# A change to a kernel

A Trainium2 kernel in raw Bass for eight cores. Each change is traced through the code before it is run; then its result is given, and at the end why.

## The inputs

The reference program's inputs, by name, type and shape, before any split over the cores:

~~~text
x: float32 [32, 128, 160]
ctx_2048: float32 [32, 128, 256]
L0_xattn_a1_wq: float32 [160, 1280]
L0_xattn_a1_wk: float32 [160, 1280]
L0_xattn_a1_wv: float32 [160, 1280]
L0_xattn_a1_wo: float32 [1280, 160]
L0_xattn_a1_bo: float32 [160]
L0_xattn_a2_wq: float32 [160, 1280]
L0_xattn_a2_wk: float32 [256, 1280]
L0_xattn_a2_wv: float32 [256, 1280]
L0_xattn_a2_wo: float32 [1280, 160]
L0_xattn_a2_bo: float32 [160]
L0_xattn_ff_w1: float32 [160, 1280]
L0_xattn_ff_b1: float32 [1280]
L0_xattn_ff_w2: float32 [640, 160]
L0_xattn_ff_b2: float32 [160]
L0_xattn_ln1_g: float32 [160]
L0_xattn_ln1_b: float32 [160]
L0_xattn_ln2_g: float32 [160]
L0_xattn_ln2_b: float32 [160]
L0_xattn_ln3_g: float32 [160]
L0_xattn_ln3_b: float32 [160]
L1_xattn_Wq: float32 [160, 160]
L1_xattn_Wk: float32 [160, 256]
L1_xattn_Wv: float32 [160, 256]
L1_xattn_Wk_ip: float32 [160, 256]
L1_xattn_Wv_ip: float32 [160, 256]
L1_xattn_Wo: float32 [160, 160]
L1_xattn_bo: float32 [160]
~~~

## The kernel

This version passes the check below. Parts that the changes do not touch are left out, as marked.

~~~python
from contextlib import ExitStack
import concourse.bass as bass
from concourse import mybir
F32 = mybir.dt.float32
F32R = mybir.dt.float32r
ACT = mybir.ActivationFunctionType
ALU = mybir.AluOpType
AX = mybir.AxisListType
CORES = 8
P = 128
B, N, C = 32 // CORES, 128, 160
T = B * N
CR = C - P
CTX = 256
KC = CTX // P
HEADS, DH = 20, 64
INNER = HEADS * DH
PAIRS = HEADS // 2
FF = 4 * C
FT = FF // P
EPS = 1e-5
SCALE = float(DH) ** -0.5
VCH = 512
VCHUNKS = -(-INNER // VCH)
H1, D1 = 20, 8
TEXT = 77
IP = N - TEXT
SCALE1 = float(D1) ** -0.5
QH = 32 // D1
Q1 = H1 // QH
W1 = B * Q1
SEGS = [(0, TEXT), (TEXT, N)]
GROUP_W = 2
OGROUPS = -(-Q1 // GROUP_W)
LAG_T, LAG_O = 3, 4
STEPS = PAIRS + LAG_O
UNITS = 2 * PAIRS
CTX_AT = 3
K_AHEAD = 2
V_LATE = {(0, 1): (0, 0), (0, 2): (0, 1), (0, 4): (1, 0), (0, 5): (1, 1), (0, 7): (2, 0), (0, 8): (2, 1), (1, 8): (2, 0), (1, 9): (2, 1)}
FILL_AT = STEPS - 2
KV_AT = {PAIRS + 2: 0, PAIRS + 3: 1}
WARM_UP = 30
LAG1_T, LAG1_V = 2, 4
QGROUP = VCH // P
GROUPS = W1 // QGROUP
KBD_SLOTS = 8
QUERY_AT = {4: 2, 6: 3}
K_STACKS = 2
HALF = INNER // 2
SLOTS = 8
# ... lines 52 to 61 left out
CHUNKS = weight_chunks()
EARLY = 12
LAYER_1 = 18
CONST_AT = 26
DVE_EARLY = 2
DVE_LOWS = range(14, 16)
POOL_FIRST = 14
CHUNKS_A_STEP = 2
T_BY_DVE = {(0, 1, 0)} | {(1, p, 0) for p in range(PAIRS)}
POOL_SKIPS = ((0, 0), (0, 6))
SPLIT_LATER = (2, 8)
HT = T // 2
KEYS_AT = {(0, FT - 2): (2,), (0, FT - 1): (3,), (1, 0): (4,)}
PARTS = [(0, 0, B), (1, 0, B), (2, 0, B // 2), (2, B // 2, B)]
def bank_tiles(projection, own):
    tiles = [(projection, 0, 0)]
    for a in range(2):
        for s in range(STEPS):
            if s < PAIRS and (a, s) != (0, 0) and (projection == "q" or a == 0 or s >= K_AHEAD):
                tiles.append((projection, a, s))
            if projection == "k" and a == 0 and PAIRS <= s < PAIRS + K_AHEAD:
                tiles.append(("k", 1, s - PAIRS))
            if (a, s) in V_LATE:
                tiles.append(("v", a, *V_LATE[a, s]))
        if a == 0:
            tiles += [("v", 1, c, j) for c in range(2) for j in range(2)]
    tiles += [("kv", b) for b in range(0 if projection == "q" else 1, B, 2)]
    tiles += [(own, h, t) for h in range(2) for t in range(FT)]
    return tiles
def places(tiles):
    return {t: i for i, t in enumerate(tiles)}
A_AT, B_AT = places(bank_tiles("q", "gate")), places(bank_tiles("k", "value"))
def v_slot(a, c):
    return (a + c) % 2
def build(nc, x_d, ctx_d, weights_d, rests_d, wo1, wo2, w2, b1_cols, rows, l1_kv, l1_wq, l1_wo, ident_d, mask_d, spread_d, out_d):
    es = ExitStack()
    with es:
        def sb(name, shape, dt=F32):
            return es.enter_context(nc.sbuf_tensor(name, shape, dt))
        def sem(name):
            return es.enter_context(nc.semaphore(name))
# ... lines 103 to 109 left out
        staging = sb("staging", [P, SLOTS * HALF])
# ... lines 111 to 114 left out
        row = sb("row", [P, 10, C])
        b1c = sb("b1c", [P, 2 * FT])
        ident = sb("ident", [P, P])
        mask = sb("mask", [P, QH + 2 + Q1 * 32])
        spread = sb("spread", [P, OGROUPS, P])
        minus_half, eps_t = sb("minus_half", [P, B]), sb("eps_t", [P, B])
        warm = sb("warm", [P, 2])
        zero = warm[:, 0:1]
        head_mask, seg_mask, sum_cols = mask[:, 0:QH], mask[:, QH:QH + 2], mask[:, QH + 2:QH + 2 + Q1 * 32]
        xc = sb("xc", [P, B, C])
        xb = sb("xb", [P, B, C])
        n_hi = sb("n_hi", [P, T], F32R)
# ... lines 127 to 131 left out
        V = sb("V", [P, 2, B, VCH])
        prob = sb("prob", [P, 2, 2, T])
        pT = sb("pT", [P, 2, T])
# ... lines 135 to 141 left out
        vz = sb("vz", [P, B * CTX + CTX])
        ctx_raw = vz[:, 0:B * CTX].rearrange("p (b d) -> p b d", b=B)
        EXT = C + 2 * CR
        n_ext = prob[:, :, :, :].rearrange("p a h n -> p (a h n)")[:, 0:B * EXT].rearrange("p (b c) -> p b c", b=B)
        v_flat = V[:, :, :, :].rearrange("p a b n -> p (a b n)")
# ... lines 147 to 153 left out
        UNIT = Q1 * P
        kv_raw = [t[:, :, :].rearrange("p k n -> p (k n)")[:, UNIT:UNIT + 2 * C] for t in (qT, kT)]
# ... lines 156 to 162 left out
        c_text, c_ip = (staging[:, i * KC * T:(i + 1) * KC * T].rearrange("p (k b n) -> p k b n", k=KC, b=B) for i in range(2))
        kT1 = staging[:, 2 * KC * T:2 * KC * T + W1 * N]
        wo3_at = 2 * KC * T + W1 * N
        wo3 = staging[:, wo3_at:wo3_at + OGROUPS * C].rearrange("p (k n) -> p k n", n=C)
        vx = [vz[:, i * H1 * 32:(i + 1) * H1 * 32] for i in range(2)]
        kbd = [split[name][i][:, k * T:(k + 1) * T] for name in ("k1", "v1") for i in range(2) for k in range(2)]
        qT1 = c_all[:, :, :, :].rearrange("p s k n -> p (s k) n")
        prob1 = prob[:, :, :, :].rearrange("p a h (q n) -> p (a h) q n", q=QH)
        wq_main = strB[:, 0:C]
        assert 2 * T + UNIT <= 2 * KC * T
        xT = staging[:, 0:T]
        xTr = staging[0:CR, T:2 * T]
        oT1 = v_flat[:, 0:2 * OGROUPS * N].rearrange("p (b k n) -> p b k n", b=2, k=OGROUPS)
        rden1 = v_flat[:, 2 * OGROUPS * N:2 * OGROUPS * N + N]
        o_raw = v_flat[:, 2 * OGROUPS * N + N:2 * OGROUPS * N + N + OGROUPS * N]
        pA, pB, pS0, pS1, pT_, pO, pY0, pY1 = (es.enter_context(nc.psum_tensor(n, [P, 512], F32)) for n in
                                               ("pA", "pB", "pS0", "pS1", "pT_", "pO", "pY0", "pY1"))
        pS = [pS0, pS1]
# ... lines 181 to 184 left out
        pT1 = [pT_, pY0]
        qT_at = [pY0 if j < 2 else pB for j in range(GROUPS)]
        y1 = pA[:, 0:C]
        o1 = [bank[:, 0:OGROUPS * N] for bank in (pO, pY1)]
        sums1 = [bank[:, OGROUPS * N:OGROUPS * N + N] for bank in (pO, pY1)]
        r1 = pA[:, 0:OGROUPS * N]
        r1_last = [bank[:, 0:N] for bank in (pB, pT_, pY0)]
        def yout(b):
            return pY[b // 2][:, (b % 2) * C:(b % 2) * C + C]
        ident_in, ln1_in, rows_in, const_in, ctx_in, wA_in, wB_in, kv1_in, stored = (
# ... lines 195 to 210 left out
            sem(n) for n in ("xT_full", "xT_done", "khi_done", "k_split", "kT_full", "kT1_done", "kbd_done", "v1_done"))
        q_full, qhi_done, q_split, qT_full, qT1_done = (
            sem(n) for n in ("q_full", "qhi_done", "q_split", "qT_full", "qT1_done"))
        s1_full, mx1_done, sub1_done, e1_done, t1_full, t1_done, av1_full, r1_done, r1_full, o_copied, o1_done, vx_zero = (
            sem(n) for n in ("s1_full", "mx1_done", "sub1_done", "e1_done", "t1_full", "t1_done", "av1_full", "r1_done",
                             "r1_full", "o_copied", "o1_done", "vx_zero"))
        y1_full, x3_done, wo3_in = sem("y1_full"), sem("x3_done"), sem("wo3_in")
        block = es.enter_context(nc.Block())
        def slot(i):
            name, part, c0, c1 = CHUNKS[i]
            k = i % SLOTS
            return staging[0:3 * CR if part == "rest" else P, k * HALF:k * HALF + c1 - c0]
# ... lines 223 to 235 left out
        def _(sp_eng):
            def load(i):
                name, part, c0, c1 = CHUNKS[i]
                if i >= SLOTS:
                    sp_eng.wait_ge(lo_done[i % SLOTS], i // SLOTS)
                if part == "rest":
                    source = rests_d[name][:, c0:c1]
                else:
                    k0 = 0 if part == "main" else part * P
                    source = weights_d[name][k0:k0 + P, c0:c1]
                sp_eng.dma_start(slot(i), source).then_inc(stage_in[i % SLOTS], 16)
            for i in range(2):
                sp_eng.dma_start(xc[:, 2 * i:2 * i + 2, :],
                                 x_d[2 * i:2 * i + 2].rearrange("b p c -> p b c")).then_inc(x_in[i], 16)
            sp_eng.wait_ge(x_in[0], 16)
            for i in range(EARLY):
                load(i)
            sp_eng.dma_start(ctx_raw, ctx_d.rearrange("b p d -> p b d")).then_inc(ctx_in, 16)
            for i in range(EARLY, LAYER_1):
                load(i)
            sp_eng.dma_start(wo[0][:, :, :], wo1.rearrange("(t p) n -> p t n", p=P)).then_inc(wA_in, 16)
            sp_eng.dma_start(row[:, 2:10, :], rows[2:10].unsqueeze(0).broadcast_to([P, 8, C])).then_inc(rows_in, 16)
            for i in range(LAYER_1, len(CHUNKS)):
                load(i)
                if i == CONST_AT:
                    sp_eng.dma_start(mask[:, :], mask_d).then_inc(const_in, 16)
                    sp_eng.dma_start(spread[:, :, :], spread_d).then_inc(const_in, 16)
                    sp_eng.dma_start(b1c[:, :], b1_cols).then_inc(const_in, 16)
                    sp_eng.dma_start(kv_w1[:, :], l1_kv[1]).then_inc(kv1_in, 16)
                if CHUNKS[i][0] == "k2" and i + 1 < len(CHUNKS) and CHUNKS[i + 1][0] == "v2":
                    sp_eng.dma_start(wo[1][:, :, :], wo2.rearrange("(t p) n -> p t n", p=P)).then_inc(wB_in, 16)
            sp_eng.wait_ge(y_full, 1)
            sp_eng.dma_start(wo[0][:, 0:FT, :], w2.rearrange("(t p) n -> p t n", p=P)).then_inc(wA_in, 16)
            sp_eng.dma_start(kv_w0, l1_kv[0]).then_inc(wA_in, 16)
            for k in range(SLOTS):
                sp_eng.wait_ge(lo_done[k], len(range(k, len(CHUNKS), SLOTS)))
            sp_eng.dma_start(wo3, l1_wo.rearrange("k p n -> p k n")).then_inc(wo3_in, 16)
            sp_eng.wait_ge(y_full, 2)
            sp_eng.dma_start(wq_main, l1_wq[0:P]).then_inc(wB_in, 16)
            sp_eng.dma_start(rest1[:, :], l1_wq[P:C]).then_inc(wB_in, 16)
            for b in range(B):
                sp_eng.wait_ge(x3_done, b + 1)
                sp_eng.dma_start(out_d[b], xc[:, b, :]).then_inc(stored, 16)
            sp_eng.wait_ge(stored, 16 * B)
        @block.gpsimd
        def _(pool):
# ... lines 282 to 285 left out
            def low(i):
                pool.wait_ge(hi_done[i % SLOTS], i // SLOTS + 1)
                rest = CHUNKS[i][1] == "rest"
                if rest:
                    pool.wait_ge(lo_done[(i - 1) % SLOTS], (i - 1) // SLOTS + 1)
                lo, values, hi = lo_operands(i)
                pool.tensor_tensor(lo, values, hi, ALU.subtract).then_inc(lo_done[i % SLOTS], 1)
                if rest:
                    pool.wait_ge(lo_done[i % SLOTS], i // SLOTS + 1)
            def root(k):
                n, b0, b1 = PARTS[k]
                pool.wait_ge(mv_ready, B * n + b1)
                pool.tensor_tensor(rstd[:, 0, b0:b1], mv[:, b0:b1, 1], eps_t[:, b0:b1], ALU.add).then_inc(var_eps, 1)
                pool.wait_ge(var_eps, k + 1)
                pool.tensor_tensor(rstd[:, 1, b0:b1], rstd[:, 0, b0:b1], minus_half[:, b0:b1], ALU.pow).then_inc(rstd_ready, 1)
            def residual(f):
                if f == 0:
                    pool.wait_ge(rows_in, 16)
                    for arrived in x_in:
                        pool.wait_ge(arrived, 16)
                else:
                    pool.wait_ge(x_done, f + 1 if f == 3 else f)
                pool.tensor_tensor(xb[:, :, :], xc[:, :, :],
                                   row[:, 6 + f, :].unsqueeze(1).broadcast_to([P, B, C]), ALU.add).then_inc(xb_ready, 1)
# ... lines 310 to 315 left out
            def context_parts(kc):
                if kc == 0:
                    for k in range(SLOTS):
                        pool.wait_ge(lo_done[k], len(range(k, len(CHUNKS), SLOTS)))
                    pool.wait_ge(c_ready, 1)
                for c, (s0, s1), (z0, z1) in ((c_text, SEGS[0], SEGS[1]), (c_ip, SEGS[1], SEGS[0])):
                    pool.tensor_tensor(
                        c[:, kc, :, s0:s1],
                        c_hi[:, kc, :].bitcast(F32).rearrange("p (b n) -> p b n", b=B)[:, :, s0:s1],
                        c_lo[:, kc, :].bitcast(F32).rearrange("p (b n) -> p b n", b=B)[:, :, s0:s1], ALU.add)
                    pool.memset(c[:, kc, :, z0:z1], 0.0).then_inc(cm_ready, 1)
# ... lines 327 to 331 left out
            for a in range(2):
                for p in range(PAIRS):
# ... lines 334 to 340 left out
                        context_parts(p - 4)
                    if (a, p) == (1, 7):
                        pool.wait_ge(cT_full, KC)
                        pool.memset(vz[:, :], 0.0).then_inc(vx_zero, 1)
                if a == 0:
                    residual(1)
                    root(1)
            def key_halves(b):
# ... lines 349 to 356 left out
                pool.tensor_tensor(stack[:, :, 0:4:2, :].bitcast(F32R), k,
                                   zero.unsqueeze(2).unsqueeze(3).broadcast_to([P, Q1, 2, 32]), ALU.add).then_inc(khi_done, 1)
                pool.wait_ge(khi_done, b + 1)
                pool.tensor_tensor(stack[:, :, 1:4:2, :], k, stack[:, :, 0:4:2, :], ALU.subtract).then_inc(k_split, 1)
            def value_parts(b):
                pool.wait_ge(vx_zero, 1)
                if b >= 2:
                    pool.wait_ge(av1_full, Q1 * (b - 1))
                for first in range(GROUP_W):
                    count = len(range(first, Q1, GROUP_W))
                    v = kv_raw[b][:, C:2 * C].rearrange("p (g h d) -> p g h d", h=QH, d=D1)[:, first::GROUP_W]
                    for sg in range(2):
                        to = vx[b % 2].rearrange("p (g h r) -> p g h r", h=QH, r=32)[:, first::GROUP_W]
                        r0 = (2 * first + sg) * D1
                        last = pool.tensor_tensor(to[:, :, :, r0:r0 + D1], v,
                                                  seg_mask[:, sg:sg + 1].unsqueeze(2).unsqueeze(3).broadcast_to([P, count, QH, D1]),
                                                  ALU.mult)
                last.then_inc(v1_done, 1)
            def block_keys(w):
                pool.wait_ge(kT1_done, w // QGROUP + 1)
                if w >= KBD_SLOTS:
                    pool.wait_ge(s1_full, w - KBD_SLOTS + 1)
                pool.tensor_tensor(kbd[w % KBD_SLOTS].rearrange("p (h n) -> p h n", h=QH),
                                   kT1[:, w * N:(w + 1) * N].unsqueeze(1).broadcast_to([P, QH, N]),
                                   head_mask.unsqueeze(2).broadcast_to([P, QH, N]), ALU.mult).then_inc(kbd_done, 1)
            for b in range(K_STACKS):
                key_halves(b)
            for k in range(2, 4):
                root(k)
            residual(2)
            for b in range(K_STACKS, B):
                key_halves(b)
            pool.wait_ge(const_in, 16 * 3)
            for w in range(KBD_SLOTS):
                block_keys(w)
                if w == 1:
                    value_parts(0)
            value_parts(1)
            residual(3)
            for w in range(KBD_SLOTS, W1):
                block_keys(w)
                if w in (Q1 + LAG1_V + KBD_SLOTS - 1, W1 - 1):
                    value_parts(2 if w < W1 - 1 else 3)
        @block.scalar
        def _(act):
            def high(i):
                act.wait_ge(stage_in[i % SLOTS], 16 * (i // SLOTS + 1))
                nc.scalar.activation(hi_part(i), slot(i), ACT.Copy).then_inc(hi_done[i % SLOTS], 1)
            def norm_halves(k):
                n, b0, b1 = PARTS[k]
                t = slice(b0 * N, b1 * N)
                act.wait_ge(nT_full, 2 * k + 1)
                nc.scalar.activation(n_hi[:, t], norm_banks[k][0][:, t], ACT.Copy).then_inc(nhi_done, 1)
                act.wait_ge(nT_full, 2 * k + 2)
# ... lines 411 to 488 left out
            def key_copy(j):
                act.wait_ge(kT_full, j + 1)
                nc.scalar.activation(kT1[:, j * T:(j + 1) * T], pS[j % 2][:, :], ACT.Copy).then_inc(kT1_done, 1)
            nc.scalar.activation(warm[:, 1:2], warm[:, 0:1], ACT.Gelu)
            def gate(h, t):
                k = h * FT + t
                act.wait_ge(a_full, A_AT["gate", h, t] + 1)
                if k == 0:
                    act.wait_ge(const_in, 16 * 3)
                if k >= 2:
                    act.wait_ge(b_done, B_AT["value", (k - 2) // FT, (k - 2) % FT] + 1)
                nc.scalar.activation(gl[:, k % 2, 0:HT], pA[:, 0:HT], ACT.Gelu, bias=b1c[:, FT + t:FT + t + 1]).then_inc(a_done, 1)
                for j in KEYS_AT.get((h, t), ()):
                    key_copy(j)
            def input_copies(i):
                act.wait_ge(xT_full, i + 1)
                t = slice(i * HT, (i + 1) * HT)
                nc.scalar.activation(xT[:, t], x_banks[i][:, 0:HT], ACT.Copy)
                nc.scalar.activation(xTr[:, t], x_banks[i][0:CR, HT:T], ACT.Copy).then_inc(xT_done, 1)
            def query_copy(j):
                act.wait_ge(qT_full, j + 1)
                if j >= 4:
                    act.wait_ge(s1_full, QGROUP * (j - 3))
                nc.scalar.activation(qT1[:, j % 4, :], qT_at[j][:, :], ACT.Copy).then_inc(qT1_done, 1)
# ... lines 513 to 532 left out
                if t == 2:
                    query_copy(0)
            nc.scalar.activation(warm[:, 1:2], warm[:, 0:1], ACT.Exp)
            for s in range(W1 + LAG1_V + 2):
                w = s - LAG1_T
                if 0 <= w < W1:
                    act.wait_ge(t1_full, w + 1)
                    if w >= 2:
                        act.wait_ge(av1_full, w - 1)
                    nc.scalar.activation(pT[:, w % 2, :], pT1[w % 2][:, :], ACT.Copy).then_inc(t1_done, 1)
                w = s
                if w < W1:
                    act.wait_ge(sub1_done, w + 1)
                    nc.scalar.activation(prob1[:, w % 4, :, :], prob1[:, w % 4, :, :], ACT.Exp).then_inc(e1_done, 1)
                if s == 1:
                    input_copies(1)
# ... lines 549 to 551 left out
                if s < W1 and s % QGROUP == 1 and s // QGROUP + 1 < GROUPS:
                    query_copy(s // QGROUP + 1)
                b, at = divmod(s - (Q1 - 1) - LAG1_V - 1, Q1)
                if at == 0 and 0 <= b < B:
                    act.wait_ge(r1_done, b + 1)
                    if b >= 1:
                        act.wait_ge(o1_done, b)
                    nc.scalar.activation(o_raw, o1[b % 2], ACT.Copy).then_inc(o_copied, 1)
        @block.tensor
        def _(pe):
            def mm(out, l, r, start, stop):
                return nc.tensor.matmul(out, l, r, start=start, stop=stop, skip_group_check=True)
            waited = set()
            def weights_ready(name, cols):
                for i, (n, _, c0, c1) in enumerate(CHUNKS):
                    if n == name and c0 < cols.stop and cols.start < c1 and i not in waited:
                        waited.add(i)
                        pe.wait_ge(lo_done[i % SLOTS], i // SLOTS + 1)
            def terms(name, cols, toks, by_token):
# ... lines 571 to 783 left out
            def window_scores(w):
                pe.wait_ge(kbd_done, w + 1)
                pe.wait_ge(qT1_done, w // QGROUP + 1)
                if w < 2:
                    pe.wait_ge(q_split, w + 1)
                else:
                    pe.wait_ge(sub1_done, w - 1)
                mm(pS[w % 2][:, :], qT1[:, w // QGROUP % 4, w % QGROUP * N:(w % QGROUP + 1) * N], kbd[w % KBD_SLOTS],
                   True, True).then_inc(s1_full, 1)
# ... lines 793 to 813 left out
                        window_scores(w)
                if t == 4:
                    query_transposes(1)
            for s in range(W1 + LAG1_V + 3):
                if 2 <= s < W1:
                    window_scores(s)
                if 1 < s < W1 and s % QGROUP == 1 and s // QGROUP + 1 < GROUPS:
# ... lines 821 to 829 left out
                if 0 <= w < W1:
# ... lines 831 to 833 left out
                    if w >= 2:
                        pe.wait_ge(t1_done, w - 1)
                    for h in range(QH):
                        last = nc.tensor.transpose(pT1[w % 2][:, h * N:(h + 1) * N], prob1[:, w % 4, h, :], ident[:, :])
                    last.then_inc(t1_full, 1)
                w = s - LAG1_V
                if 0 <= w < W1:
                    b, g = divmod(w, Q1)
                    k, first = divmod(g, GROUP_W)
                    pe.wait_ge(t1_done, w + 1)
                    pe.wait_ge(v1_done, b + 1)
                    if g == 0:
                        if b >= 2:
                            pe.wait_ge(o1_done, b - 1)
                        if b == 1:
                            pe.wait_ge(q_split, B)
                    for h in range(QH):
                        z = (g * QH + h) * 32
                        mm(o1[b % 2][32 * h:32 * h + 32, k * N:(k + 1) * N], vx[b % 2][:, z:z + 32],
                           pT[:, w % 2, h * N:(h + 1) * N], g == 0, first == GROUP_W - 1)
                    for h in range(QH):
                        last = mm(sums1[b % 2][32 * h:32 * h + 32, :], sum_cols[:, g * 32:g * 32 + 32],
                                  pT[:, w % 2, h * N:(h + 1) * N], False, g == Q1 - 1)
                    last.then_inc(av1_full, 1)
                b, at = divmod(s - (Q1 - 1) - LAG1_V - 1, Q1)
                if at == 0 and 0 <= b < B:
                    pe.wait_ge(r1_done, b + 1)
                    if b >= 1:
                        pe.wait_ge(x3_done, b)
                    for k in range(OGROUPS):
                        if b == B - 1:
                            mm(r1_last[k], spread[:, k, :], rden1, True, True).then_inc(r1_full, 1)
                        else:
                            last = mm(r1[:, k * N:(k + 1) * N], spread[:, k, :], rden1, True, True)
                    if b < B - 1:
                        last.then_inc(r1_full, 1)
                b, at = divmod(s - (Q1 - 1) - LAG1_V - 3, Q1)
                if at == 0 and 0 <= b < B:
                    if b == 0:
                        pe.wait_ge(wo3_in, 16)
                    for k in range(OGROUPS):
                        pe.wait_ge(o1_done, b + 1 + (k if b == B - 1 else 0))
                        last = mm(y1, oT1[:, b % 2, k, :], wo3[:, k, :], k == 0, k == OGROUPS - 1)
                    last.then_inc(y1_full, 1)
        @block.vector
        def _(dve):
            def low(i):
                dve.wait_ge(hi_done[i % SLOTS], i // SLOTS + 1)
                lo, raw, hi = lo_operands(i)
                nc.vector.tensor_tensor(lo, raw, hi, ALU.subtract).then_inc(lo_done[i % SLOTS], 1)
            def high(i):
                dve.wait_ge(stage_in[i % SLOTS], 16 * (i // SLOTS + 1))
                if CHUNKS[i][0] == "w1" and CHUNKS[i - 1][0] != "w1":
                    dve.wait_ge(a_full, A_AT["q", 0, PAIRS - 1] + 1)
                nc.vector.tensor_copy(hi_part(i), slot(i)).then_inc(hi_done[i % SLOTS], 1)
# ... lines 889 to 1025 left out
            def hidden(h, t):
                k = h * FT + t
                dve.wait_ge(b_full, B_AT["value", h, t] + 1)
                dve.wait_ge(a_done, A_AT["gate", h, t] + 1)
                nc.vector.scalar_tensor_tensor(out=hT[:, t, h * HT:(h + 1) * HT], in0=pB[:, 0:HT], scalar=b1c[:, t:t + 1],
                                               in1=gl[:, k % 2, 0:HT], op0=ALU.add, op1=ALU.mult).then_inc(b_done, 1)
            def query_lows(b):
                dve.wait_ge(qhi_done, 2 * (b // 2) + 2 if b >= 2 else b + 1)
                q = q_at[b].rearrange("p (g d) -> p g d", g=Q1).unsqueeze(2).broadcast_to([P, Q1, 2, 32])
                stack = q_stack[b]
                nc.vector.tensor_tensor(stack[:, :, 2:4, :], q, stack[:, :, 0:2, :], ALU.subtract).then_inc(q_split, 1)
            def shift(w):
# ... lines 1038 to 1040 left out
                for sg, (s0, s1) in enumerate(SEGS):
                    nc.vector.tensor_reduce(top[:, sg, :], sc[:, :, s0:s1], AX.X, ALU.max, negate=True).then_inc(mx1_done, 1)
                if w >= 4:
                    dve.wait_ge(t1_full, w - 3)
                for sg, (s0, s1) in enumerate(SEGS):
                    dve.wait_ge(mx1_done, 2 * w + sg + 1)
                    last = nc.vector.tensor_tensor(prob1[:, w % 4, :, s0:s1], sc[:, :, s0:s1],
                                                   top[:, sg, :].unsqueeze(2).broadcast_to([P, QH, s1 - s0]), ALU.add)
                last.then_inc(sub1_done, 1)
            def sums_inverted(b):
                dve.wait_ge(av1_full, Q1 * (b + 1))
                if b >= 1:
                    dve.wait_ge(r1_full, b)
                nc.vector.reciprocal(rden1, sums1[b % 2]).then_inc(r1_done, 1)
            def attended(b):
                dve.wait_ge(o_copied, b + 1)
                if b >= 2:
                    dve.wait_ge(y1_full, b - 1)
                if b < B - 1:
                    dve.wait_ge(r1_full, b + 1)
                    nc.vector.tensor_tensor(oT1[:, b % 2, :, :].rearrange("p k n -> p (k n)"), o_raw, r1,
                                            ALU.mult).then_inc(o1_done, 1)
                else:
                    for k in range(OGROUPS):
                        dve.wait_ge(r1_full, b + 1 + k)
                        nc.vector.tensor_tensor(oT1[:, b % 2, k, :], o_raw[:, k * N:(k + 1) * N], r1_last[k],
                                                ALU.mult).then_inc(o1_done, 1)
            def result(b):
                dve.wait_ge(xb_ready, 4)
                dve.wait_ge(y1_full, b + 1)
                nc.vector.tensor_tensor(xc[:, b, :], y1, xb[:, b, :], ALU.add).then_inc(x3_done, 1)
            dve.wait_ge(const_in, 16 * 3)
            for t in range(FT):
                hidden(0, t)
                if t == 0:
# ... lines 1076 to 1086 left out
            for s in range(W1 + LAG1_V + 4):
                if 2 <= s < W1:
                    shift(s)
                if s in QUERY_AT:
                    query_lows(QUERY_AT[s])
                b, at = divmod(s - (Q1 - 1) - LAG1_V, Q1)
                if at == 0 and 0 <= b < B:
                    sums_inverted(b)
                b, at = divmod(s - (Q1 - 1) - LAG1_V - 2, Q1)
                if at == 0 and 0 <= b < B:
                    attended(b)
                b, at = divmod(s - (Q1 - 1) - LAG1_V - 4, Q1)
                if at == 0 and 0 <= b < B:
                    result(b)
def kernel(**inputs):
    import numpy as np
    import concourse.bacc as bacc
    from concourse.bass_utils import run_bass_kernel_spmd as run
    def f(name):
        return np.asarray(inputs[name])
# ... lines 1107 to 1114 left out
    rows = ["L0_xattn_ln1_g", "L0_xattn_ln1_b", "L0_xattn_ln2_g", "L0_xattn_ln2_b", "L0_xattn_ln3_g", "L0_xattn_ln3_b",
            "L0_xattn_a1_bo", "L0_xattn_a2_bo", "L0_xattn_ff_b2", "L1_xattn_bo"]
    a["rows"] = np.stack([f(r) for r in rows])
    kv = [np.concatenate([f(f"L1_xattn_Wk{s}").T, f(f"L1_xattn_Wv{s}").T], axis=1).reshape(KC, P, 2 * C) for s in ("", "_ip")]
    a["l1_kv"] = np.concatenate(kv, axis=2)
    a["l1_wq"] = f("L1_xattn_Wq").T
    heads_wo = f("L1_xattn_Wo").T.reshape(Q1, QH, D1, C)
    wo3 = np.zeros((OGROUPS, QH, GROUP_W, 2, D1, C), np.float32)
    for g in range(Q1):
        wo3[g // GROUP_W, :, g % GROUP_W] = heads_wo[g][:, None]
    a["l1_wo"] = wo3.reshape(OGROUPS, P, C)
    heads = np.arange(P)[:, None] % 32 // D1 == np.arange(QH)[None, :]
    text = np.arange(P)[:, None] < TEXT
    sums = np.zeros((P, Q1, 32), bool)
    sums[:, 0, 2 * Q1:] = True
    spread = np.zeros((QH, 32, OGROUPS, QH, GROUP_W, 2, D1), np.float32)
    for g in range(Q1):
        for sg in range(2):
            sums[:, g, 2 * g + sg] = (text if sg == 0 else ~text)[:, 0]
            for h in range(QH):
                spread[h, 2 * g + sg, g // GROUP_W, h, g % GROUP_W, sg] = 1.0
    a["mask"] = np.concatenate([heads, text, ~text, sums.reshape(P, Q1 * 32)], axis=1).astype(np.float32)
    a["spread"] = spread.reshape(P, OGROUPS, P)
    a["ident"] = np.eye(P, dtype=np.float32)
    nc = bacc.Bacc("TRN2", target_bir_lowering=False, num_devices=1)
    arrays, aps = {}, {}
    for name, v in a.items():
        arrays[f"in_{name}"] = v = np.ascontiguousarray(v)
        shape = (B, *v.shape[1:]) if name in ("x", "ctx") else v.shape
        aps[name] = nc.dram_tensor(f"in_{name}", shape, mybir.dt.from_np(v.dtype), kind="ExternalInput").ap()
    out = nc.dram_tensor("out", (B, N, C), F32, kind="ExternalOutput").ap()
    build(nc, aps["x"], aps["ctx"], {n: aps[n] for n in split}, {n: aps[n + "_rest"] for n in split if n + "_rest" in aps},
          aps["wo1"], aps["wo2"], aps["w2"], aps["b1_cols"], aps["rows"], aps["l1_kv"], aps["l1_wq"], aps["l1_wo"],
          aps["ident"], aps["mask"], aps["spread"], out)
    per_core = [{n: v[c * B:(c + 1) * B] if n in ("in_x", "in_ctx") else v for n, v in arrays.items()} for c in range(CORES)]
    r = run(nc, per_core, core_ids=list(range(CORES)))
    return np.concatenate([r.results[c]["out"] for c in range(CORES)], axis=0)
~~~

## The check

Each version is built for the chip and then run in the instruction-level simulator with its race detector on. The run must end, and the outputs must be finite and agree with the reference within bounds. A version can fail by a data race, a semaphore race, a deadlock, NaN or inf, wrong values, a read of memory that it has not written, or a refusal by the build. The simulator fills memory that was never written with NaN and refuses most reads of bytes that still belong to an earlier tile.

## Change 1, to the kernel above

~~~diff
--- before.py
+++ after.py
@@ -30,8 +30,10 @@
 Q1 = H1 // QH
 W1 = B * Q1
 SEGS = [(0, TEXT), (TEXT, N)]
-GROUP_W = 2
-OGROUPS = -(-Q1 // GROUP_W)
+VW = 2 * D1 + 2
+FIRST_HEADS = P // D1
+OPARTS = [(b, 0, H1) for b in range(B - 1)] + [(B - 1, 0, FIRST_HEADS), (B - 1, FIRST_HEADS, H1)]
+LAST = len(OPARTS) - 1
 LAG_T, LAG_O = 3, 4
 STEPS = PAIRS + LAG_O
 UNITS = 2 * PAIRS
@@ -93,7 +95,7 @@
 A_AT, B_AT = places(bank_tiles("q", "gate")), places(bank_tiles("k", "value"))
 def v_slot(a, c):
     return (a + c) % 2
-def build(nc, x_d, ctx_d, weights_d, rests_d, wo1, wo2, w2, b1_cols, rows, l1_kv, l1_wq, l1_wo, ident_d, mask_d, spread_d, out_d):
+def build(nc, x_d, ctx_d, weights_d, rests_d, wo1, wo2, w2, b1_cols, rows, l1_kv, l1_wq, l1_wo, ident_d, mask_d, out_d):
     es = ExitStack()
     with es:
         def sb(name, shape, dt=F32):
@@ -115,12 +117,11 @@
         row = sb("row", [P, 10, C])
         b1c = sb("b1c", [P, 2 * FT])
         ident = sb("ident", [P, P])
-        mask = sb("mask", [P, QH + 2 + Q1 * 32])
-        spread = sb("spread", [P, OGROUPS, P])
+        mask = sb("mask", [P, QH + 2])
         minus_half, eps_t = sb("minus_half", [P, B]), sb("eps_t", [P, B])
         warm = sb("warm", [P, 2])
         zero = warm[:, 0:1]
-        head_mask, seg_mask, sum_cols = mask[:, 0:QH], mask[:, QH:QH + 2], mask[:, QH + 2:QH + 2 + Q1 * 32]
+        head_mask, seg_mask = mask[:, 0:QH], mask[:, QH:QH + 2]
         xc = sb("xc", [P, B, C])
         xb = sb("xb", [P, B, C])
         n_hi = sb("n_hi", [P, T], F32R)
@@ -163,8 +164,8 @@
         c_text, c_ip = (staging[:, i * KC * T:(i + 1) * KC * T].rearrange("p (k b n) -> p k b n", k=KC, b=B) for i in range(2))
         kT1 = staging[:, 2 * KC * T:2 * KC * T + W1 * N]
         wo3_at = 2 * KC * T + W1 * N
-        wo3 = staging[:, wo3_at:wo3_at + OGROUPS * C].rearrange("p (k n) -> p k n", n=C)
-        vx = [vz[:, i * H1 * 32:(i + 1) * H1 * 32] for i in range(2)]
+        wo3 = staging[:, wo3_at:wo3_at + 2 * C].rearrange("p (k n) -> p k n", n=C)
+        vx = [vz[:, i * H1 * VW:(i + 1) * H1 * VW].rearrange("p (h r) -> p h r", r=VW) for i in range(2)]
         kbd = [split[name][i][:, k * T:(k + 1) * T] for name in ("k1", "v1") for i in range(2) for k in range(2)]
         qT1 = c_all[:, :, :, :].rearrange("p s k n -> p (s k) n")
         prob1 = prob[:, :, :, :].rearrange("p a h (q n) -> p (a h) q n", q=QH)
@@ -172,9 +173,12 @@
         assert 2 * T + UNIT <= 2 * KC * T
         xT = staging[:, 0:T]
         xTr = staging[0:CR, T:2 * T]
-        oT1 = v_flat[:, 0:2 * OGROUPS * N].rearrange("p (b k n) -> p b k n", b=2, k=OGROUPS)
-        rden1 = v_flat[:, 2 * OGROUPS * N:2 * OGROUPS * N + N]
-        o_raw = v_flat[:, 2 * OGROUPS * N + N:2 * OGROUPS * N + N + OGROUPS * N]
+        oT1 = v_flat[:, 0:2 * 2 * N].rearrange("p (b k n) -> p b k n", b=2, k=2)
+        o_raw = v_flat[:, 4 * N:4 * N + H1 * VW].rearrange("p (h r) -> p h r", r=VW)
+        scaled_at = 4 * N + H1 * VW
+        o_scaled = v_flat[:, scaled_at:scaled_at + 2 * C].rearrange("p (h s d) -> p h s d", s=2, d=D1)
+        o_sum = v_flat[:, scaled_at + 2 * C:scaled_at + 3 * C]
+        rden1 = v_flat[:, scaled_at + 3 * C:scaled_at + 3 * C + 2 * H1].rearrange("p (h s) -> p h s", s=2)
         pA, pB, pS0, pS1, pT_, pO, pY0, pY1 = (es.enter_context(nc.psum_tensor(n, [P, 512], F32)) for n in
                                                ("pA", "pB", "pS0", "pS1", "pT_", "pO", "pY0", "pY1"))
         pS = [pS0, pS1]
@@ -185,10 +189,12 @@
         pT1 = [pT_, pY0]
         qT_at = [pY0 if j < 2 else pB for j in range(GROUPS)]
         y1 = pA[:, 0:C]
-        o1 = [bank[:, 0:OGROUPS * N] for bank in (pO, pY1)]
-        sums1 = [bank[:, OGROUPS * N:OGROUPS * N + N] for bank in (pO, pY1)]
-        r1 = pA[:, 0:OGROUPS * N]
-        r1_last = [bank[:, 0:N] for bank in (pB, pT_, pY0)]
+        o1 = [bank[:, 0:H1 * VW].rearrange("p (h r) -> p h r", r=VW) for bank in (pO, pY1)]
+        def o_bank(b, h0):
+            return o1[b % 2 if (b, h0) != (B - 1, FIRST_HEADS) else (b - 1) % 2]
+        oT_main = pA[:, 2 * P:2 * P + N]
+        def oT_rest(b):
+            return pA[0:CR, 2 * P + N:2 * P + 2 * N] if b < B - 1 else pB[0:CR, 0:N]
         def yout(b):
             return pY[b // 2][:, (b % 2) * C:(b % 2) * C + C]
         ident_in, ln1_in, rows_in, const_in, ctx_in, wA_in, wB_in, kv1_in, stored = (
@@ -211,9 +217,10 @@
             sem(n) for n in ("xT_full", "xT_done", "khi_done", "k_split", "kT_full", "kT1_done", "kbd_done", "v1_done"))
         q_full, qhi_done, q_split, qT_full, qT1_done = (
             sem(n) for n in ("q_full", "qhi_done", "q_split", "qT_full", "qT1_done"))
-        s1_full, mx1_done, sub1_done, e1_done, t1_full, t1_done, av1_full, r1_done, r1_full, o_copied, o1_done, vx_zero = (
+        s1_full, mx1_done, sub1_done, e1_done, t1_full, t1_done, av1_full, r1_done, o_copied, o_mul, o_added = (
             sem(n) for n in ("s1_full", "mx1_done", "sub1_done", "e1_done", "t1_full", "t1_done", "av1_full", "r1_done",
-                             "r1_full", "o_copied", "o1_done", "vx_zero"))
+                             "o_copied", "o_mul", "o_added"))
+        oT1_full, oT1_done, vx_sums = sem("oT1_full"), sem("oT1_done"), sem("vx_sums")
         y1_full, x3_done, wo3_in = sem("y1_full"), sem("x3_done"), sem("wo3_in")
         block = es.enter_context(nc.Block())
         def slot(i):
@@ -259,7 +266,6 @@
                 load(i)
                 if i == CONST_AT:
                     sp_eng.dma_start(mask[:, :], mask_d).then_inc(const_in, 16)
-                    sp_eng.dma_start(spread[:, :, :], spread_d).then_inc(const_in, 16)
                     sp_eng.dma_start(b1c[:, :], b1_cols).then_inc(const_in, 16)
                     sp_eng.dma_start(kv_w1[:, :], l1_kv[1]).then_inc(kv1_in, 16)
                 if CHUNKS[i][0] == "k2" and i + 1 < len(CHUNKS) and CHUNKS[i + 1][0] == "v2":
@@ -269,7 +275,8 @@
             sp_eng.dma_start(kv_w0, l1_kv[0]).then_inc(wA_in, 16)
             for k in range(SLOTS):
                 sp_eng.wait_ge(lo_done[k], len(range(k, len(CHUNKS), SLOTS)))
-            sp_eng.dma_start(wo3, l1_wo.rearrange("k p n -> p k n")).then_inc(wo3_in, 16)
+            sp_eng.dma_start(wo3[:, 0, :], l1_wo[0:P]).then_inc(wo3_in, 16)
+            sp_eng.dma_start(wo3[0:CR, 1, :], l1_wo[P:C]).then_inc(wo3_in, 16)
             sp_eng.wait_ge(y_full, 2)
             sp_eng.dma_start(wq_main, l1_wq[0:P]).then_inc(wB_in, 16)
             sp_eng.dma_start(rest1[:, :], l1_wq[P:C]).then_inc(wB_in, 16)
@@ -341,7 +348,11 @@
                         context_parts(p - 4)
                     if (a, p) == (1, 7):
                         pool.wait_ge(cT_full, KC)
-                        pool.memset(vz[:, :], 0.0).then_inc(vx_zero, 1)
+                        pool.wait_ge(const_in, 16 * 2)
+                        for i in range(2):
+                            last = pool.tensor_tensor(vx[i][:, :, 2 * D1:VW], seg_mask.unsqueeze(1).broadcast_to([P, H1, 2]),
+                                                      zero.unsqueeze(2).broadcast_to([P, H1, 2]), ALU.add)
+                        last.then_inc(vx_sums, 1)
                 if a == 0:
                     residual(1)
                     root(1)
@@ -359,19 +370,24 @@
                 pool.wait_ge(khi_done, b + 1)
                 pool.tensor_tensor(stack[:, :, 1:4:2, :], k, stack[:, :, 0:4:2, :], ALU.subtract).then_inc(k_split, 1)
             def value_parts(b):
-                pool.wait_ge(vx_zero, 1)
                 if b >= 2:
                     pool.wait_ge(av1_full, Q1 * (b - 1))
-                for first in range(GROUP_W):
-                    count = len(range(first, Q1, GROUP_W))
-                    v = kv_raw[b][:, C:2 * C].rearrange("p (g h d) -> p g h d", h=QH, d=D1)[:, first::GROUP_W]
-                    for sg in range(2):
-                        to = vx[b % 2].rearrange("p (g h r) -> p g h r", h=QH, r=32)[:, first::GROUP_W]
-                        r0 = (2 * first + sg) * D1
-                        last = pool.tensor_tensor(to[:, :, :, r0:r0 + D1], v,
-                                                  seg_mask[:, sg:sg + 1].unsqueeze(2).unsqueeze(3).broadcast_to([P, count, QH, D1]),
-                                                  ALU.mult)
+                v = kv_raw[b][:, C:2 * C].rearrange("p (h d) -> p h d", d=D1)
+                for sg in range(2):
+                    last = pool.tensor_tensor(vx[b % 2][:, :, sg * D1:(sg + 1) * D1], v,
+                                              seg_mask[:, sg:sg + 1].unsqueeze(2).broadcast_to([P, H1, D1]), ALU.mult)
                 last.then_inc(v1_done, 1)
+            def divided(i):
+                b, h0, h1 = OPARTS[i]
+                pool.wait_ge(r1_done, i + 1)
+                pool.tensor_tensor(o_scaled[:, h0:h1, :, :],
+                                   o_raw[:, h0:h1, 0:2 * D1].rearrange("p h (s d) -> p h s d", s=2),
+                                   rden1[:, h0:h1, :].unsqueeze(3).broadcast_to([P, h1 - h0, 2, D1]), ALU.mult).then_inc(o_mul, 1)
+                pool.wait_ge(o_mul, i + 1)
+                if i >= 1:
+                    pool.wait_ge(oT1_full, i)
+                pool.tensor_tensor(o_sum[:, h0 * D1:h1 * D1].rearrange("p (h d) -> p h d", d=D1), o_scaled[:, h0:h1, 0, :],
+                                   o_scaled[:, h0:h1, 1, :], ALU.add).then_inc(o_added, 1)
             def block_keys(w):
                 pool.wait_ge(kT1_done, w // QGROUP + 1)
                 if w >= KBD_SLOTS:
@@ -386,7 +402,7 @@
             residual(2)
             for b in range(K_STACKS, B):
                 key_halves(b)
-            pool.wait_ge(const_in, 16 * 3)
+            pool.wait_ge(const_in, 16 * 2)
             for w in range(KBD_SLOTS):
                 block_keys(w)
                 if w == 1:
@@ -395,8 +411,13 @@
             residual(3)
             for w in range(KBD_SLOTS, W1):
                 block_keys(w)
-                if w in (Q1 + LAG1_V + KBD_SLOTS - 1, W1 - 1):
-                    value_parts(2 if w < W1 - 1 else 3)
+                if w == Q1 + LAG1_V + KBD_SLOTS - 1:
+                    value_parts(2)
+                if w == Q1 + LAG1_V + KBD_SLOTS:
+                    divided(0)
+            value_parts(3)
+            for i in range(1, LAST):
+                divided(i)
         @block.scalar
         def _(act):
             def high(i):
@@ -494,7 +515,7 @@
                 k = h * FT + t
                 act.wait_ge(a_full, A_AT["gate", h, t] + 1)
                 if k == 0:
-                    act.wait_ge(const_in, 16 * 3)
+                    act.wait_ge(const_in, 16 * 2)
                 if k >= 2:
                     act.wait_ge(b_done, B_AT["value", (k - 2) // FT, (k - 2) % FT] + 1)
                 nc.scalar.activation(gl[:, k % 2, 0:HT], pA[:, 0:HT], ACT.Gelu, bias=b1c[:, FT + t:FT + t + 1]).then_inc(a_done, 1)
@@ -533,7 +554,26 @@
                 if t == 2:
                     query_copy(0)
             nc.scalar.activation(warm[:, 1:2], warm[:, 0:1], ACT.Exp)
+            def attended_copy(i):
+                b, h0, h1 = OPARTS[i]
+                act.wait_ge(av1_full, Q1 * b + h1 // QH)
+                if i >= 1:
+                    act.wait_ge(o_mul, i)
+                nc.scalar.activation(o_raw[:, h0:h1, :], o_bank(b, h0)[:, h0:h1, :], ACT.Copy).then_inc(o_copied, 1)
+            def turned_copies(i):
+                b, h0, h1 = OPARTS[i]
+                act.wait_ge(oT1_full, i + 1)
+                if b >= 2:
+                    act.wait_ge(y1_full, b - 1)
+                if h0 == 0:
+                    last = nc.scalar.activation(oT1[:, b % 2, 0, :], oT_main, ACT.Copy)
+                if h1 == H1:
+                    last = nc.scalar.activation(oT1[0:CR, b % 2, 1, :], oT_rest(b), ACT.Copy)
+                last.then_inc(oT1_done, 1)
             for s in range(W1 + LAG1_V + 2):
+                b, at = divmod(s - (Q1 - 1) - LAG1_V - 4, Q1)
+                if at == 0 and 0 <= b < B - 1:
+                    turned_copies(b)
                 w = s - LAG1_T
                 if 0 <= w < W1:
                     act.wait_ge(t1_full, w + 1)
@@ -552,11 +592,12 @@
                 if s < W1 and s % QGROUP == 1 and s // QGROUP + 1 < GROUPS:
                     query_copy(s // QGROUP + 1)
                 b, at = divmod(s - (Q1 - 1) - LAG1_V - 1, Q1)
-                if at == 0 and 0 <= b < B:
-                    act.wait_ge(r1_done, b + 1)
-                    if b >= 1:
-                        act.wait_ge(o1_done, b)
-                    nc.scalar.activation(o_raw, o1[b % 2], ACT.Copy).then_inc(o_copied, 1)
+                if at == 0 and 0 <= b < B - 1:
+                    attended_copy(b)
+                if s == W1 + LAG1_V - 1:
+                    attended_copy(LAST - 1)
+            for i in (LAST - 1, LAST):
+                turned_copies(i)
         @block.tensor
         def _(pe):
             def mm(out, l, r, start, stop):
@@ -814,6 +855,25 @@
                         window_scores(w)
                 if t == 4:
                     query_transposes(1)
+            def turned(i):
+                b, h0, h1 = OPARTS[i]
+                pe.wait_ge(o_added, i + 1)
+                if b >= 1:
+                    pe.wait_ge(x3_done, b)
+                if h0 == 0:
+                    last = nc.tensor.transpose(oT_main, o_sum[:, 0:P], ident[:, :])
+                if h1 == H1:
+                    last = nc.tensor.transpose(oT_rest(b), o_sum[:, P:C], ident[:, :])
+                last.then_inc(oT1_full, 1)
+            def y1_product(i):
+                b, h0, h1 = OPARTS[i]
+                if i == 0:
+                    pe.wait_ge(wo3_in, 16 * 2)
+                pe.wait_ge(oT1_done, i + 1)
+                if h0 == 0:
+                    mm(y1, oT1[:, b % 2, 0, :], wo3[:, 0, :], True, False)
+                if h1 == H1:
+                    mm(y1, oT1[0:CR, b % 2, 1, :], wo3[0:CR, 1, :], False, True).then_inc(y1_full, 1)
             for s in range(W1 + LAG1_V + 3):
                 if 2 <= s < W1:
                     window_scores(s)
@@ -839,42 +899,30 @@
                 w = s - LAG1_V
                 if 0 <= w < W1:
                     b, g = divmod(w, Q1)
-                    k, first = divmod(g, GROUP_W)
                     pe.wait_ge(t1_done, w + 1)
                     pe.wait_ge(v1_done, b + 1)
+                    if w == 0:
+                        pe.wait_ge(vx_sums, 1)
                     if g == 0:
                         if b >= 2:
-                            pe.wait_ge(o1_done, b - 1)
+                            pe.wait_ge(o_copied, b - 1)
+                    if w == W1 - 1:
+                        pe.wait_ge(o_copied, b)
                         if b == 1:
                             pe.wait_ge(q_split, B)
                     for h in range(QH):
-                        z = (g * QH + h) * 32
-                        mm(o1[b % 2][32 * h:32 * h + 32, k * N:(k + 1) * N], vx[b % 2][:, z:z + 32],
-                           pT[:, w % 2, h * N:(h + 1) * N], g == 0, first == GROUP_W - 1)
-                    for h in range(QH):
-                        last = mm(sums1[b % 2][32 * h:32 * h + 32, :], sum_cols[:, g * 32:g * 32 + 32],
-                                  pT[:, w % 2, h * N:(h + 1) * N], False, g == Q1 - 1)
+                        last = mm(o_bank(b, g * QH)[:, g * QH + h, :], pT[:, w % 2, h * N:(h + 1) * N], vx[b % 2][:, g * QH + h, :],
+                                  True, True)
                     last.then_inc(av1_full, 1)
-                b, at = divmod(s - (Q1 - 1) - LAG1_V - 1, Q1)
-                if at == 0 and 0 <= b < B:
-                    pe.wait_ge(r1_done, b + 1)
-                    if b >= 1:
-                        pe.wait_ge(x3_done, b)
-                    for k in range(OGROUPS):
-                        if b == B - 1:
-                            mm(r1_last[k], spread[:, k, :], rden1, True, True).then_inc(r1_full, 1)
-                        else:
-                            last = mm(r1[:, k * N:(k + 1) * N], spread[:, k, :], rden1, True, True)
-                    if b < B - 1:
-                        last.then_inc(r1_full, 1)
                 b, at = divmod(s - (Q1 - 1) - LAG1_V - 3, Q1)
-                if at == 0 and 0 <= b < B:
-                    if b == 0:
-                        pe.wait_ge(wo3_in, 16)
-                    for k in range(OGROUPS):
-                        pe.wait_ge(o1_done, b + 1 + (k if b == B - 1 else 0))
-                        last = mm(y1, oT1[:, b % 2, k, :], wo3[:, k, :], k == 0, k == OGROUPS - 1)
-                    last.then_inc(y1_full, 1)
+                if at == 0 and 0 <= b < B - 1:
+                    turned(b)
+                b, at = divmod(s - (Q1 - 1) - LAG1_V - 4, Q1)
+                if at == 0 and 0 <= b < B - 1:
+                    y1_product(b)
+            for i in (LAST - 1, LAST):
+                turned(i)
+                y1_product(i)
         @block.vector
         def _(dve):
             def low(i):
@@ -1047,29 +1095,30 @@
                     last = nc.vector.tensor_tensor(prob1[:, w % 4, :, s0:s1], sc[:, :, s0:s1],
                                                    top[:, sg, :].unsqueeze(2).broadcast_to([P, QH, s1 - s0]), ALU.add)
                 last.then_inc(sub1_done, 1)
-            def sums_inverted(b):
-                dve.wait_ge(av1_full, Q1 * (b + 1))
-                if b >= 1:
-                    dve.wait_ge(r1_full, b)
-                nc.vector.reciprocal(rden1, sums1[b % 2]).then_inc(r1_done, 1)
-            def attended(b):
-                dve.wait_ge(o_copied, b + 1)
-                if b >= 2:
-                    dve.wait_ge(y1_full, b - 1)
-                if b < B - 1:
-                    dve.wait_ge(r1_full, b + 1)
-                    nc.vector.tensor_tensor(oT1[:, b % 2, :, :].rearrange("p k n -> p (k n)"), o_raw, r1,
-                                            ALU.mult).then_inc(o1_done, 1)
+            def sums_inverted(i):
+                b, h0, h1 = OPARTS[i]
+                if i < LAST:
+                    dve.wait_ge(o_copied, i + 1)
+                    sums = o_raw
                 else:
-                    for k in range(OGROUPS):
-                        dve.wait_ge(r1_full, b + 1 + k)
-                        nc.vector.tensor_tensor(oT1[:, b % 2, k, :], o_raw[:, k * N:(k + 1) * N], r1_last[k],
-                                                ALU.mult).then_inc(o1_done, 1)
+                    dve.wait_ge(av1_full, W1)
+                    sums = o_bank(b, h0)
+                nc.vector.reciprocal(rden1[:, h0:h1, :], sums[:, h0:h1, 2 * D1:VW]).then_inc(r1_done, 1)
+            def divided(i):
+                b, h0, h1 = OPARTS[i]
+                dve.wait_ge(r1_done, i + 1)
+                nc.vector.tensor_tensor(o_scaled[:, h0:h1, :, :],
+                                        o_bank(b, h0)[:, h0:h1, 0:2 * D1].rearrange("p h (s d) -> p h s d", s=2),
+                                        rden1[:, h0:h1, :].unsqueeze(3).broadcast_to([P, h1 - h0, 2, D1]),
+                                        ALU.mult).then_inc(o_mul, 1)
+                dve.wait_ge(o_mul, i + 1)
+                nc.vector.tensor_tensor(o_sum[:, h0 * D1:h1 * D1].rearrange("p (h d) -> p h d", d=D1), o_scaled[:, h0:h1, 0, :],
+                                        o_scaled[:, h0:h1, 1, :], ALU.add).then_inc(o_added, 1)
             def result(b):
                 dve.wait_ge(xb_ready, 4)
                 dve.wait_ge(y1_full, b + 1)
                 nc.vector.tensor_tensor(xc[:, b, :], y1, xb[:, b, :], ALU.add).then_inc(x3_done, 1)
-            dve.wait_ge(const_in, 16 * 3)
+            dve.wait_ge(const_in, 16 * 2)
             for t in range(FT):
                 hidden(0, t)
                 if t == 0:
@@ -1089,15 +1138,17 @@
                     shift(s)
                 if s in QUERY_AT:
                     query_lows(QUERY_AT[s])
-                b, at = divmod(s - (Q1 - 1) - LAG1_V, Q1)
-                if at == 0 and 0 <= b < B:
+                b, at = divmod(s - (Q1 - 1) - LAG1_V - 1, Q1)
+                if at == 0 and 0 <= b < B - 1:
                     sums_inverted(b)
-                b, at = divmod(s - (Q1 - 1) - LAG1_V - 2, Q1)
-                if at == 0 and 0 <= b < B:
-                    attended(b)
-                b, at = divmod(s - (Q1 - 1) - LAG1_V - 4, Q1)
-                if at == 0 and 0 <= b < B:
+                if s == W1 + LAG1_V - 1:
+                    sums_inverted(LAST - 1)
+                b, at = divmod(s - (Q1 - 1) - LAG1_V - 5, Q1)
+                if at == 0 and 0 <= b < B - 1:
                     result(b)
+            sums_inverted(LAST)
+            divided(LAST)
+            result(B - 1)
 def kernel(**inputs):
     import numpy as np
     import concourse.bacc as bacc
@@ -1118,23 +1169,10 @@
     kv = [np.concatenate([f(f"L1_xattn_Wk{s}").T, f(f"L1_xattn_Wv{s}").T], axis=1).reshape(KC, P, 2 * C) for s in ("", "_ip")]
     a["l1_kv"] = np.concatenate(kv, axis=2)
     a["l1_wq"] = f("L1_xattn_Wq").T
-    heads_wo = f("L1_xattn_Wo").T.reshape(Q1, QH, D1, C)
-    wo3 = np.zeros((OGROUPS, QH, GROUP_W, 2, D1, C), np.float32)
-    for g in range(Q1):
-        wo3[g // GROUP_W, :, g % GROUP_W] = heads_wo[g][:, None]
-    a["l1_wo"] = wo3.reshape(OGROUPS, P, C)
+    a["l1_wo"] = f("L1_xattn_Wo").T
     heads = np.arange(P)[:, None] % 32 // D1 == np.arange(QH)[None, :]
     text = np.arange(P)[:, None] < TEXT
-    sums = np.zeros((P, Q1, 32), bool)
-    sums[:, 0, 2 * Q1:] = True
-    spread = np.zeros((QH, 32, OGROUPS, QH, GROUP_W, 2, D1), np.float32)
-    for g in range(Q1):
-        for sg in range(2):
-            sums[:, g, 2 * g + sg] = (text if sg == 0 else ~text)[:, 0]
-            for h in range(QH):
-                spread[h, 2 * g + sg, g // GROUP_W, h, g % GROUP_W, sg] = 1.0
-    a["mask"] = np.concatenate([heads, text, ~text, sums.reshape(P, Q1 * 32)], axis=1).astype(np.float32)
-    a["spread"] = spread.reshape(P, OGROUPS, P)
+    a["mask"] = np.concatenate([heads, text, ~text], axis=1).astype(np.float32)
     a["ident"] = np.eye(P, dtype=np.float32)
     nc = bacc.Bacc("TRN2", target_bir_lowering=False, num_devices=1)
     arrays, aps = {}, {}
@@ -1145,7 +1183,7 @@
     out = nc.dram_tensor("out", (B, N, C), F32, kind="ExternalOutput").ap()
     build(nc, aps["x"], aps["ctx"], {n: aps[n] for n in split}, {n: aps[n + "_rest"] for n in split if n + "_rest" in aps},
           aps["wo1"], aps["wo2"], aps["w2"], aps["b1_cols"], aps["rows"], aps["l1_kv"], aps["l1_wq"], aps["l1_wo"],
-          aps["ident"], aps["mask"], aps["spread"], out)
+          aps["ident"], aps["mask"], out)
     per_core = [{n: v[c * B:(c + 1) * B] if n in ("in_x", "in_ctx") else v for n, v in arrays.items()} for c in range(CORES)]
     r = run(nc, per_core, core_ids=list(range(CORES)))
     return np.concatenate([r.results[c]["out"] for c in range(CORES)], axis=0)
~~~

### Trace

1. Hunks in order.
   - Constants: `VW` = 18, `FIRST_HEADS` = 16, `OPARTS` = (0,0,20), (1,0,20), (2,0,20), (3,0,16), (3,16,20), `LAST` = 4.
   - SBUF: `spread` goes and `mask` shrinks to 6 columns. `wo3` becomes two blocks. `vx` and the `v_flat` views are re-cut.
   - PSUM: `o1` becomes token-major in pO/pY1. `oT_main` and `oT_rest` go into pA, the last rest into pB.
   - Semaphores: `r1_full`, `o1_done`, `vx_zero` go; `o_mul`, `o_added`, `oT1_full`, `oT1_done`, `vx_sums` come.
   - SP: one constant DMA fewer, two for `wo3`.
   - Pool: sum columns, shorter `value_parts`, new `divided(0..3)`.
   - ACT: `attended_copy`, `turned_copies`.
   - PE: `turned`, `y1_product`, new window product, moved waits.
   - DVE: new `sums_inverted`, `divided(LAST)`, tail.
   - Host: `l1_wo` is the plain transpose.

2. Sizes. `o1` takes 20·18 = 360 fp32 columns of 512. `vx` takes 720 of the 1280 columns of `vz`. `v_flat` is used up to 512+360+320+160+40 = 1392 of 4096. `oT_main` is pA 256..384, the rest 384..512, and `y1` is 0..160. All fit.

3. Are all `vx` bytes written now that the memset is gone? `value_parts` writes columns 0..15 of each head, and the Pool add of `seg_mask` and `zero` writes 16..17 for both slots. PE waits `v1_done` and, at w = 0, `vx_sums`. The initialiser of `zero` is in left-out lines.

4. `const_in`: the mask and b1c DMAs give 32, and every printed wait became `16 * 2`. Could the new Pool wait at (1, 7) hang? It follows `pool.wait_ge(cT_full, KC)`. The call sites of `context_parts` are partly left out, but its kc = 0 branch needs every chunk's `lo_done`, so SP must have run through its chunk loop. No cycle appears.

5. The wait `pe.wait_ge(q_split, B)` now sits under `if w == W1 - 1`, where b = 3, so `b == 1` never holds and the wait is gone. Does w = 5 then write pY1 while DVE still reads queries there?
   - PE reaches w = 5 at s = 9 after `window_scores(9)`, which waits `sub1_done` ≥ 8, the increment of `shift(7)`.
   - DVE issues `query_lows(2)` at s = 4 and `query_lows(3)` at s = 6, both ahead of `shift(7)` at s = 7.
   - The Trainium skill describes the Vector queue as strict FIFO, each op normally starting after the pipe empties. The two `query_lows` therefore read before `shift(7)` signals, and the lost wait is covered.

6. Window products. For w = 0 the output is `o_bank(0, 0)[:, h, :]`, [128, 18], with stationary `pT` [keys, tokens] and moving `vx` [keys, 18]. Each head is one `True, True` group on its own columns, so clearing the bank's bits costs no data.
   - At w = 10, pO is reused after `o_copied` ≥ 1; at w = 15, pY1 after ≥ 2.
   - At w = 19, heads 16..19 go to `o1[0]` = pO after `o_copied` ≥ 3, which `attended_copy(2)` gives. ACT then reads pY1 at s = 23 while PE writes pO: different banks.

7. pA in the tail. The Trainium skill says a start clears a whole bank's written bits on its quadrants. Does a transpose fall between the two halves of `y1`? For b < 3 both transposes precede `y1_product(b)`, which waits `oT1_done`. For b = 3 the first half is written, then `turned(4)` transposes into pB, so pA's bits survive. `turned` waits `x3_done` ≥ b before overwriting pA, so `result` has finished reading.

8. Progress, first batch: PE w = 4 at s = 8 gives `av1_full` 5. ACT copies at s = 9, DVE inverts at s = 9, and Pool runs `divided(0)` after `block_keys(17)`, which needs only `s1_full` ≥ 10. `turned(0)` is at s = 11, `turned_copies(0)` and `y1_product(0)` at s = 12, `result(0)` at s = 13. A middle batch, b = 2: copy and inversion at s = 19, transposes at 21, product at 22, result at 23. No wait points backwards.

9. Reuse of `o_raw` and `rden1`: `attended_copy(1)` waits `o_mul` ≥ 1, and `sums_inverted(1)` waits `o_copied` ≥ 2 behind it, so Pool's reads are over. `oT1[b % 2]` is rewritten after `y1_full` ≥ b − 1. Both hold.

10. The tail has two producers for `o_mul` and `o_added`. Pool runs `divided(1)` to `divided(3)`; DVE runs `divided(4)`. Does anything order Pool's part 3 before DVE's part 4?
    - At s = 23 `sums_inverted(3)` raises `r1_done` to 4, releasing Pool's multiply for part 3.
    - DVE goes on to `result(2)` and then `sums_inverted(4)`, which waits only `dve.wait_ge(av1_full, W1)`.
    - Its own reciprocal makes `r1_done` 5, and `dve.wait_ge(r1_done, i + 1)` passes.
    - DVE's multiply increments `o_mul` with no preceding wait on Pool's part 3.

11. Consequence for `o_mul`. After part 2 it stands at 3 (`attended_copy(3)` needed that). Two unordered increments now compete for 4: Pool's multiply of heads 0..15 and DVE's of heads 16..19. Pool then executes `pool.wait_ge(o_mul, i + 1)` with i = 3, that is ≥ 4. If DVE's increment arrives first, this wait passes while Pool's own multiply is unfinished, and the add may read stale `o_scaled[:, 0:16]`. DVE's own wait for ≥ 5 needs both increments, so that one is unambiguous.

12. The same shape holds for `o_added`. DVE's `o_mul` ≥ 5 shows that both multiplies are done, but says nothing of Pool's add, which also waits `oT1_full` ≥ 3. Either add can supply count 4. PE's `turned(3)` waits `pe.wait_ge(o_added, i + 1)` = 4 and transposes `o_sum[:, 0:P]`, Pool's columns. If DVE's add takes the count to 4 first, PE reads columns that Pool has not finished. `turned(4)` at ≥ 5 is sound.

13. Could another edge order the two engines? DVE's remaining waits in the tail are `o_copied` ≥ 4, `y1_full` ≥ 3, `av1_full` ≥ 20 and its own `r1_done`. None comes after Pool's part 3, so step 10 stands.

14. Weighing. Memory sizes, banks and the first three batches hold, and the dead `q_split` wait is covered by `sub1_done`. The fault is in the tail: `o_mul` ≥ 4 on Pool is met first, then `o_added` ≥ 4 on PE, each satisfiable by either of two unordered increments. The missing ordering is present on every schedule, though wrong data needs unlucky timing. The data hazards on `o_scaled` and `o_sum` follow from the ambiguous waits. The forecast is a semaphore race.

Verdict before the run: it fails with a semaphore race (chance of passing: 6 in 100).

### Result

The version failed with a semaphore race.

~~~text
SemaphoreRace: DVE (I-3786) increments semaphore 189:o_mul from 4 to 5 and is not ordered after Pool (I-461)'s wait for it >= 4, which can be met by Pool (I-459) (incremented it to 4) and also by this update: on hardware the wait may pass after either.
~~~

## Trying a fix

Steps 10 to 12 found this: the message's update from 4 to 5 is DVE's `divided(4)` multiply, I-459 is Pool's `divided(3)` multiply and I-461 follows Pool's `o_mul` wait for 4. One DVE wait for `o_added` at 4 also closes step 12's twin.

~~~diff
--- before.py
+++ after.py
@@ -1108,4 +1108,5 @@
                 b, h0, h1 = OPARTS[i]
                 dve.wait_ge(r1_done, i + 1)
+                dve.wait_ge(o_added, i)
                 nc.vector.tensor_tensor(o_scaled[:, h0:h1, :, :],
                                         o_bank(b, h0)[:, h0:h1, 0:2 * D1].rearrange("p h (s d) -> p h s d", s=2),
~~~

Pool raises `o_added` to 4 only after its wait for `o_mul` at 4, so both DVE increments now follow Pool's. The new risk is a cycle: Pool's part 3 needs `r1_done` at 4 and `oT1_full` at 3, both supplied before DVE reaches `divided(4)`, so none appears. A later fault in the tail, hidden by the first, remains possible but none was found in its banks and counts. Chance of passing: 88 in 100.

The patched version passed the check.

The run confirms that the added wait removes the report and that no cycle or hidden fault shows; the patched version was not run on a chip. It cures both counters with more order than needed: a DVE wait for `o_mul` at 4 before its multiply and one for `o_added` at 4 before its add would also order both counts, without holding the multiply for Pool's add. No run tested `o_added` alone. The dead `q_split` wait under `if w == W1 - 1` is left and should be moved back under `if g == 0`.

## Why change 1 failed

An increment that a wait did not count is safe if ordered after that wait or after the increments it counted; here it was ordered after neither. That rule is the tools' own. Before the change, DVE alone raised `o1_done`, in its own order.

On a chip (not run), the reported pair is unclear: Pool's multiply and add both start at partition 0, so each core rereads its own partitions, and the Trainium skill's warning concerns partitions that a different core wrote. The shared `o_added` is harmful by the code: DVE's add can take it to 4, and PE's `turned(3)` transposes `o_sum[:, 0:P]` while Pool's add is unfinished.

The trace in hindsight. The forecast was right, and by the real cause: steps 10 and 11 name the unordered increments and the ≥ 4 wait that the message prints. Step 8 is false in "needs only `s1_full` ≥ 10": `block_keys(17)` also waits `kT1_done` ≥ 5. Step 13's list of "remaining waits" omits `xb_ready` ≥ 4 in `result(2)`, which adds no order after part 3. It also omits DVE's `o_mul` ≥ 5 and `result(3)`'s `y1_full` ≥ 4; both stand behind DVE's multiply, so they cannot order its increment. Step 11's stale read by Pool of its own partitions is a guess. Step 5 rests on the left-out `q_at`, step 3 on the initialiser of `zero`, step 4 partly on left-out calls. The failing result does not settle the lost `q_split` wait of step 5; the patched version leaves it as it is and passes the check, race detector included.

To carry over. When two engines raise one counting semaphore, take each wait and each increment that the wait does not count. Check that the increment is ordered after the wait, or after the increments that the wait counted; if neither holds and the increment can supply the count in place of a counted one, the wait can pass on the wrong part.
